# A change to a kernel

A Trainium2 kernel in raw Bass. Each change is traced through the code before it is run; then its result is given, and at the end why.

## The inputs

The reference program's inputs, by name, type and shape:

~~~text
x: float32 [1250, 768]
src: int32 [20000]
dst: int32 [20000]
edge_type_3: int32 [20000]
node_type_3: int32 [1250]
L0_gnn_norm_g: float32 [768]
L0_gnn_norm_b: float32 [768]
L0_gnn_W1: float32 [768, 768]
L0_gnn_a_src1: float32 [4, 192]
L0_gnn_a_dst1: float32 [4, 192]
L0_gnn_b1: float32 [768]
L0_gnn_W2: float32 [768, 192]
L0_gnn_a_src2: float32 [2, 96]
L0_gnn_a_dst2: float32 [2, 96]
L0_gnn_b2: float32 [192]
L0_gnn_Wu: float32 [960, 768]
L0_gnn_bu: float32 [768]
L1_gnn_W1: float32 [768, 768]
L1_gnn_b1: float32 [768]
L1_gnn_W2: float32 [768, 768]
L1_gnn_b2: float32 [768]
L2_gnn_W1: float32 [768, 1024]
L2_gnn_a_src1: float32 [4, 256]
L2_gnn_a_dst1: float32 [4, 256]
L2_gnn_b1: float32 [1024]
L2_gnn_g1: float32 [1024]
L2_gnn_be1: float32 [1024]
L2_gnn_Wr1: float32 [768, 1024]
L2_gnn_br1: float32 [1024]
L2_gnn_W2: float32 [1024, 768]
L2_gnn_a_src2: float32 [1, 768]
L2_gnn_a_dst2: float32 [1, 768]
L2_gnn_b2: float32 [768]
L2_gnn_g2: float32 [768]
L2_gnn_be2: float32 [768]
L2_gnn_Wr2: float32 [1024, 768]
L2_gnn_br2: float32 [768]
L3_gnn_node_emb: float32 [3, 128]
L3_gnn_w_rel1: float32 [3, 896, 896]
L3_gnn_w_root1: float32 [896, 896]
L3_gnn_b1: float32 [896]
L3_gnn_w_rel2: float32 [3, 896, 768]
L3_gnn_w_root2: float32 [896, 768]
L3_gnn_b2: float32 [768]
L3_gnn_w_rel3: float32 [3, 768, 768]
L3_gnn_w_root3: float32 [768, 768]
L3_gnn_b3: float32 [768]
~~~

## The kernel

This version passes the check below. Parts that the changes do not touch are left out, as marked.

~~~python
import collections
from contextlib import ExitStack
import numpy as np
import concourse.bass as bass
import concourse.mybir as mybir
F32 = mybir.dt.float32
F32R = mybir.dt.float32r
F16 = mybir.dt.float16
BF16 = mybir.dt.bfloat16
I32 = mybir.dt.int32
U16 = mybir.dt.uint16
ALU = mybir.AluOpType
# ... lines 13 to 15 left out
P = 125
NT = 10
N = P * NT
D = 768
# ... lines 20 to 27 left out
BANK = 512
# ... lines 29 to 37 left out
class Signals:
    def __init__(self, nc):
        self.nc, self.sems = nc, []
    def new(self, name):
        self.sems.append(self.nc.alloc_semaphore(name))
        return self.sems[-1]
    def __enter__(self):
        return self
    def __exit__(self, *_):
        self.nc.clear_and_free_semaphores(self.sems)
        self.nc.all_engine_barrier()
class Kernel:
    N_CONSTS = 11
    def __init__(self, nc, ctx):
        def sb(name, shape, dt):
            return ctx.enter_context(nc.sbuf_tensor(name, shape, dt))
        self.psum = ctx.enter_context(nc.psum_tensor("psum", [128, 8, BANK], F32))
        self.ident = sb("ident", [128, 128], F32)
# ... lines 56 to 63 left out
        self.c_out = ctx.enter_context(nc.semaphore("c_out"))
        self.inv_out = ctx.enter_context(nc.semaphore("inv_out"))
        self.consts = ctx.enter_context(nc.semaphore("consts"))
        self.x_in = ctx.enter_context(nc.semaphore("x_in"))
        self.gain_in = ctx.enter_context(nc.semaphore("gain_in"))
def count_matrices(nc, k, src, dst, etype, x, x_rows, gain, gain_rows):
    with ExitStack() as ctx:
        signals = ctx.enter_context(Signals(nc))
        def sb(name, shape, dt):
            return ctx.enter_context(nc.sbuf_tensor(name, shape, dt))
        def sem(name):
            return signals.new(name)
# ... lines 76 to 103 left out
        turned = sem("cm_turned")
# ... lines 105 to 111 left out
        with nc.Block(no_gpsimd_drain=True) as block:
            @block.sync
            def _(sp):
                for n, a in enumerate((src, dst, etype)):
                    sp.dma_start(edges_i[:, n], a.rearrange("(h c e) -> c h e", h=2, e=P)).then_inc(edges_in, 16)
                for n, a in enumerate(gain):
                    sp.dma_start(gain_rows[:, n], a.partition_broadcast(P)).then_inc(k.x_in, 16)
                for t in range(NT):
                    sp.dma_start(x_rows[:, t], x.rearrange("(t p) f -> p t f", p=P)[:, t]).then_inc(k.x_in, 16)
                for g in range(4):
                    cols = slice(g * N // 5, (g + 1) * N // 5)
                    sp.wait_ge(acc_free, 2 + TILES // 5 * (g + 1))
                    for r in range(REL):
                        sp.dma_start(k.c_dram[r][:, :, cols], k.counts[:, :, r, cols]).then_inc(k.c_out, 16)
            @block.gpsimd
            def _(pool):
                pool.iota(node_iota[:], [[1, N]], base=0, channel_multiplier=0,
                          allow_small_or_imprecise_dtypes=True).then_inc(consts, 1)
                pool.iota(q_iota[:], [[1, Q]], base=0, channel_multiplier=0,
                          allow_small_or_imprecise_dtypes=True).then_inc(consts, 1)
                pool.iota(tile_base[:], [[J, TILES]], base=0, channel_multiplier=0,
                          allow_small_or_imprecise_dtypes=True).then_inc(consts, 1)
                pool.iota(chunk_no[:], [[CP, 2]], base=0, channel_multiplier=1,
                          allow_small_or_imprecise_dtypes=True).then_inc(consts, 1)
                pool.iota(chunk_rev[:], [[-CP, 2]], base=CH - 1, channel_multiplier=-1,
                          allow_small_or_imprecise_dtypes=True).then_inc(consts, 1)
                pool.wait_ge(chain, 11)
                pool.partition_all_reduce(call[:], cbest[:], CP, RMAX).then_inc(ranged, 1)
            @block.vector
            def _(dve):
# ... lines 142 to 165 left out
                dve.wait_ge(turned, 1)
# ... lines 167 to 200 left out
            def _(pe):
# ... lines 202 to 208 left out
                ins.then_inc(turned, 1)
# ... lines 210 to 240 left out
            def _(act):
                act.sem_inc(acc_free, 2)
                def copy_tile(n, v):
                    act.wait_ge(acc_ready, n + 1)
                    for b0 in range(0, NT, PER_BANK):
                        nb = min(PER_BANK, NT - b0)
                        acc = ps[0:P, BANKS * v + b0 // PER_BANK, :nb * Q].rearrange("p (b r j) -> p b r j", b=nb, j=J)
                        act.copy(k.counts[:, b0:b0 + nb, :, bass.ds(n * J, J)], acc)
                    at = NT % PER_BANK * Q
                    sums = ps[0:P, BANKS * v + NT // PER_BANK, at:at + Q].rearrange("p (r j) -> p r j", j=J)
                    act.copy(k.degrees[:, :, bass.ds(n * J, J)], sums).then_inc(acc_free, 1)
                with act.Fori(0, TILES // 2) as i:
                    for v in range(2):
                        copy_tile(2 * i + v, v)
                if TILES % 2:
                    copy_tile(TILES - 1, 0)
def constants(nc, k):
    with nc.Block(no_gpsimd_drain=True) as block:
        @block.gpsimd
        def _(pool):
            pool.memset(k.ident[:], 0.0).then_inc(k.consts, 1)
            pool.memset(k.ones[:], 1.0).then_inc(k.consts, 1)
            pool.memset(k.zeros[:], 0.0).then_inc(k.consts, 1)
            pool.memset(k.eps[:], EPS).then_inc(k.consts, 1)
            pool.memset(k.ones16[:], 1.0).then_inc(k.consts, 1)
            pool.wait_ge(k.consts, 1)
            pool.affine_select(out=k.ident[:], in_=k.ident[:], compare_op=ALU.not_equal, fill=1.0, base=0,
                               pattern=[[-1, 128]], channel_multiplier=1).then_inc(k.consts, 1)
            pool.wait_ge(k.consts, 6)
            pool.tensor_copy(k.ident16[:], k.ident[:]).then_inc(k.consts, 1)
            pool.iota(k.type_of[:], [[1, 1]], base=0, channel_multiplier=1,
                      allow_small_or_imprecise_dtypes=True).then_inc(k.consts, 1)
            pool.wait_ge(k.consts, 8)
            pool.tensor_scalar(k.low_row[:], k.type_of[:], float(REL), -1.0, ALU.is_ge, ALU.mult).then_inc(k.consts, 1)
            pool.wait_ge(k.consts, 9)
            pool.tensor_scalar(k.low_three[:], k.low_row[:], float(REL), None, ALU.mult).then_inc(k.consts, 1)
            pool.wait_ge(k.consts, 10)
            pool.tensor_tensor(k.type_of[:], k.type_of[:], k.low_three[:], ALU.add).then_inc(k.consts, 1)
def finish_counts(nc, k):
    with ExitStack() as ctx:
        signals = ctx.enter_context(Signals(nc))
        def sb(name, shape, dt):
            return ctx.enter_context(nc.sbuf_tensor(name, shape, dt))
        def sem(name):
            return signals.new(name)
# ... lines 286 to 296 left out
        turned = sem("fc_turned")
# ... lines 298 to 303 left out
        with nc.Block(no_gpsimd_drain=True) as block:
            @block.sync
            def _(sp):
                for r in range(REL):
                    sp.dma_start(k.c_dram[r][:, :, 4 * N // 5:], k.counts[:, :, r, 4 * N // 5:]).then_inc(k.c_out, 16)
                sp.wait_ge(deg_chain, 13)
                sp.dma_start(k.inv_dram.rearrange("r (t p) -> p r t", p=P), k.inv[:],
                             allow_slow_non_contiguous=True).then_inc(k.inv_out, 16)
                sp.wait_ge(k.c_out, 16 * REL * 5)
            @block.gpsimd
            def _(pool):
                pool.wait_ge(deg_chain, 9)
                pool.partition_all_reduce(widest_all[:], widest[:], P, RMAX).then_inc(maxed, 1)
            @block.vector
            def _(dve):
# ... lines 319 to 329 left out
                dve.tensor_tensor(last_diag, last_diag, k.ident[0:P, 0:P], ALU.add).then_inc(summed, 1)
# ... lines 331 to 353 left out
            def _(act):
                for i in range(NT):
                    for h in range(2):
                        act.wait_ge(turned, 2 * i + h + 1)
                        act.activation(k.mask[:, i, h * 5 * P:(h + 1) * 5 * P].rearrange("p (b s) -> p b s", s=P),
                                       ps16[0:P, h, 0:5 * PITCH].rearrange("p (b s) -> p b s", s=PITCH)[:, :, :P],
                                       ACT.Copy, bias=NEG, scale=-NEG).then_inc(mask_out, 1)
                act.wait_ge(deg_chain, 9)
                act.activation(degree[:, REL], degree[:, REL], ACT.Sqrt).then_inc(root, 1)
            @block.tensor
            def _(pe):
                for i in range(NT):
                    for h in range(2):
                        n = 2 * i + h
                        pe.wait_ge(link_ready, NT)
                        if n >= 2:
                            pe.wait_ge(mask_out, n - 1)
                        for b in range(5):
                            ins = pe.transpose(ps16[0:P, h, b * PITCH:b * PITCH + P], linked[:, 5 * h + b, i * P:(i + 1) * P],
                                               k.ident16[0:P, 0:P])
                        ins.then_inc(turned, 1)
def turn_rows(nc, k, tag, width, rows, ht, ln=False, relu=False, gain=None, extra=(), x_out=None, relu2=None,
# ... lines 376 to 380 left out
    with ExitStack() as ctx:
        signals = ctx.enter_context(Signals(nc))
        def sb(name, shape, dt):
            return ctx.enter_context(nc.sbuf_tensor(f"{tag}_{name}", shape, dt))
        def sem(name):
            return signals.new(f"{tag}_{name}")
# ... lines 387 to 389 left out
        add = sb("add", [P, 2, width], F32) if extra else None
        gb = sb("gb", [P, 2, width], F32) if gain or gain2 else None
        def piece(t, q):
# ... lines 393 to 395 left out
            if in_place and len(rows.shape) == 4:
                ch = rows.shape[3] // size * size
                return rs[:, t, at // ch, at % ch:at % ch + size]
            return rs[:, t, at:min(at + size, width)]
# ... lines 400 to 409 left out
        bias_cols = sb("bias_cols", [size, kb], F32) if bias is not None else None
        bias_in = sem("bias_in")
# ... lines 412 to 419 left out
        turned = sem("turned")
# ... lines 421 to 438 left out
        tables = EmbTables(nc, k, ctx, signals, *table) if table else None
        with nc.Block(no_gpsimd_drain=True) as block:
            @block.sync
            def _(sp):
# ... lines 443 to 446 left out
                if gb is not None:
                    for n, a in enumerate(gain or gain2):
                        sp.dma_start(gb[:, n], a.partition_broadcast(P)).then_inc(gained, 16)
                if emb:
                    sp.dma_start(table[:], emb[0].partition_broadcast(P)).then_inc(emb_in, 16)
                    sp.dma_start(ntype_i[:], emb[1].rearrange("(t p) -> p t", p=P),
                                 allow_slow_non_contiguous=True).then_inc(emb_in, 16)
                if bias is not None:
                    sp.dma_start(bias_cols[:], bias.rearrange("(b p) -> p b", p=size),
                                 allow_slow_non_contiguous=True).then_inc(bias_in, 16)
# ... lines 457 to 476 left out
            def _(dve):
# ... lines 478 to 520 left out
                def second_round(t):
                    if x_out is not None:
                        dve.wait_ge(stored[t % 2], 16 * (t // 2 + 1))
                    if ht2 is not None:
                        dve.wait_ge(turned, halves * (1 if t == 0 else 2 * t))
# ... lines 526 to 536 left out
                def take_low(n, t):
                    for h in range(halves):
                        dve.wait_ge(taken, n * halves + h + 1)
                        at, end = 4 * h, min(kb, 4 * h + 4)
                        bank = 2 * (n % 2) + h
                        dve.tensor_tensor(low[:, at:end, t * P:(t + 1) * P],
                                          k.psum[:, bank, 0:(end - at) * P].rearrange("p (b n) -> p b n", n=P),
                                          ht[:, at:end, t * P:(t + 1) * P].bitcast(F32),
                                          ALU.subtract).then_inc(low_taken, 1)
                def take_biased(n, t):
                    for h in range(halves):
                        dve.wait_ge(turned, n * halves + h + 1)
                        at, end = 4 * h, min(kb, 4 * h + 4)
                        bank = 2 * (n % 2) + h
                        dve.tensor_tensor(ht[:, at:end, t * P:(t + 1) * P],
                                          k.psum[0:size, bank, 0:(end - at) * P].rearrange("p (b n) -> p b n", n=P),
                                          bias_cols[:, at:end].unsqueeze(2).broadcast_to([size, end - at, P]),
                                          ALU.add).then_inc(taken, 1)
                if bias is not None:
                    dve.wait_ge(bias_in, 16)
# ... lines 557 to 588 left out
            def _(act):
                roots = [0]
                def root_of(t):
                    roots[0] += 1
                    act.wait_ge(var_ready, roots[0])
                    act.activation(rstd[:, t:t + 1], mv[:, t, 1:2], ACT.Sqrt, bias=k.eps[0:P, 0:1]).then_inc(root, 1)
                def take(out, n, t):
                    for h in range(halves):
                        act.wait_ge(turned, n * halves + h + 1)
                        lo, hi = 4 * h, min(kb, 4 * h + 4)
                        full = sum(1 for q in range(lo, hi) if wide - size * q >= size)
                        bank = 2 * (n % 2) + h
                        if full:
                            ins = act.copy(out[0:size, lo:lo + full, t * P:(t + 1) * P],
                                           k.psum[0:size, bank, 0:full * P].rearrange("p (b n) -> p b n", n=P))
                        if full < hi - lo:
                            w = wide - size * (hi - 1)
                            ins = act.copy(out[0:w, hi - 1, t * P:(t + 1) * P],
                                           k.psum[0:w, bank, full * P:(full + 1) * P])
                        ins.then_inc(taken, 1)
                n = 0
                for t in range(NT + 3):
                    if ln and t < NT:
                        root_of(t)
                    if two_rounds and 1 <= t <= NT:
                        root_of(t - 1)
                    if tables and 2 <= t < 6:
                        tables.round_up(act, (2 * t - 4, 2 * t - 3))
                    for o, tile in turned_at(t - 1) if bias is None else []:
                        take(outs[o], n, tile)
                        n += 1
            @block.tensor
            def _(pe):
                n = 0
                for t in range(NT + 2):
                    if tables and 1 <= t < 5:
                        tables.multiply(pe, (2 * t - 2, 2 * t - 1))
                    for o, tile in turned_at(t):
                        pe.wait_ge(rows_ready, n + 1)
                        for h in range(halves):
                            if n >= 2:
                                pe.wait_ge(taken, (n - 2) * halves + h + 1)
                                if low is not None:
                                    pe.wait_ge(low_taken, (n - 2) * halves + h + 1)
                            for b in range(4 * h, min(kb, 4 * h + 4)):
                                w = min(size, wide - size * b)
                                ins = pe.transpose(k.psum[0:w, 2 * (n % 2) + h, (b - 4 * h) * P:(b - 4 * h + 1) * P],
# ... lines 636 to 641 stand in the diff
    halves = 2
    second = kind in ("both", "next")
    own = given is None and rows.shape[0] != P
    padded = not own and len(rows.shape) == 4
    n_st = rows.shape[2] if padded else 2
    span = width // n_st
    R = 3
    with ExitStack() as ctx:
        signals = ctx.enter_context(Signals(nc))
        def sb(name, shape, dt=F32):
            return ctx.enter_context(nc.sbuf_tensor(f"{tag}_{name}", shape, dt))
        def sem(name):
            return signals.new(f"{tag}_{name}")
        rs = given if given is not None else sb("rows", [P, NT, width]) if own else rows
        gb = gain_given if gain_given is not None else sb("gb", [P, 2, width]) if gain else None
        RES = 4 if kind == "next" else 2
        add_r = sb("add_r", [P, RES, width]) if res is not None else None
        ring = sb("ring", [P, R, width]) if second else None
        st1 = sb("st1", [P, NT, n_st, 6])
        st2 = sb("st2", [P, NT, 2, 6])
        mv = sb("mv", [P, 2, NT, 2])
        rstd = sb("rstd", [P, 2, NT])
        less = sb("less", [P, 2, NT])
        tables = EmbTables(nc, k, ctx, signals, *table) if table else None
        loaded = [sem(f"loaded{t}") for t in range(NT)] if own else []
        gained = sem("gained")
        r_in = [sem(f"r_in{n}") for n in range(RES)]
        stat1 = sem("stat1")
# ... lines 670 to 685 left out
        turned = sem("turned")
# ... lines 687 to 707 left out
        with nc.Block(no_gpsimd_drain=True) as block:
            @block.sync
            def _(sp):
                if own:
                    src = rows.rearrange("(t p) f -> p t f", p=P)
                    for t in range(NT):
                        sp.dma_start(rs[:, t, :width], src[:, t]).then_inc(loaded[t], 16)
                if gain and gain_given is None:
                    for n, a in enumerate(gain):
                        sp.dma_start(gb[:, n], a.partition_broadcast(P)).then_inc(gained, 16)
                if tables:
                    tables.load(sp)
                for i in range(NT + 2):
                    t = i - 2
                    if t >= 0 and x_out is not None:
                        sp.wait_ge(y_made, t + 1)
                        sp.dma_start(x_out.rearrange("(t p) f -> p t f", p=P)[:, t], row(t)).then_inc(stored, 16)
                    if tables and i == 8:
                        tables.store(sp)
                    if i < NT and res is not None and kind == "gain":
                        if i >= 2:
                            sp.wait_ge(y_made, i - 1)
                        sp.dma_start(add_r[:, i % 2], res.rearrange("(t p) f -> p t f", p=P)[:, i]).then_inc(r_in[i % 2], 16)
                if x_out is not None:
                    sp.wait_ge(stored, 16 * NT)
                if tables:
                    tables.finish(sp)
            @block.gpsimd
            def _(pool):
                if kind == "gain":
                    for t in range(NT):
                        pool.wait_ge(r_in[t % 2], 16 * (t // 2 + 1))
                        pool.wait_ge(clipped, t + 1)
                        pool.tensor_tensor(row(t), row(t), like(add_r[:, t % 2]), ALU.add).then_inc(y_made, 1)
                if kind == "next":
                    for t in range(NT):
                        if t >= RES:
                            pool.wait_ge(y_made, t - RES + 1)
                        pool.dma_start(add_r[:, t % RES],
                                       res.rearrange("(t p) f -> p t f", p=P)[:, t]).then_inc(r_in[t % RES], 16)
            @block.vector
            def _(dve):
# ... lines 750 to 802 left out
                def scale2(t):
                    gains_here()
                    dve.wait_ge(var2, t + 1)
                    if t >= R:
                        dve.wait_ge(turned, halves * (order.index((1, t - R)) + 1))
# ... lines 808 to 815 left out
                def take_low(t):
                    n = lows[0]
                    for h in range(halves):
                        dve.wait_ge(taken, n * halves + h + 1)
                        at, end = 4 * h, min(kb, 4 * h + 4)
                        bank = 2 * (n % 2) + h
                        dve.tensor_tensor(low[:, at:end, t * P:(t + 1) * P],
                                          k.psum[:, bank, 0:(end - at) * P].rearrange("p (b n) -> p b n", n=P),
# ... lines 824 to 828 left out
                for i in range(last):
# ... lines 830 to 841 left out
                    if second and at(i - 2):
                        stats2(i - 2)
                    if second and at(i - 3):
# ... lines 845 to 847 left out
                    if second and at(i - 2):
# ... lines 849 to 859 left out
            def _(act):
                n = 0
                def take(o, t):
                    for h in range(halves):
                        act.wait_ge(turned, n * halves + h + 1)
                        at, end = 4 * h, min(kb, 4 * h + 4)
                        act.copy(outs[o][:, at:end, t * P:(t + 1) * P],
                                 k.psum[:, 2 * (n % 2) + h, 0:(end - at) * P].rearrange("p (b n) -> p b n",
                                                                                     n=P)).then_inc(taken, 1)
                for i in range(last):
# ... lines 870 to 885 left out
                    if 0 <= t < NT and kind == "next":
                        act.wait_ge(less2, t + 1)
                        if t >= R:
                            act.wait_ge(turned, halves * (order.index((0, t - R)) + 1))
# ... lines 890 to 897 left out
            def _(pe):
                n = 0
                for i in range(last):
                    if tables and 1 <= i < 5:
                        tables.multiply(pe, (2 * i - 2, 2 * i - 1))
                    for o, t in turning(i):
                        if kind == "next" or o == 1:
                            pe.wait_ge(ring_made, t + 1)
                        else:
                            pe.wait_ge(y_made, t + 1)
                        for h in range(halves):
                            if n >= 2:
                                pe.wait_ge(taken, (n - 2) * halves + h + 1)
                                if low is not None:
                                    pe.wait_ge(low_taken, (n - 2) * halves + h + 1)
                            for b in range(4 * h, min(kb, 4 * h + 4)):
                                ins = pe.transpose(k.psum[0:128, 2 * (n % 2) + h, (b - 4 * h) * P:(b - 4 * h + 1) * P],
                                                   piece(o, t, b), k.ident[0:P, 0:P])
                            ins.then_inc(turned, 1)
                        n += 1
# ... lines 918 to 922 left out
    def __init__(self, w, to, bias=None, count=None, pre=None, post=None, fin=None, out=None, x=None, v=None,
                 dots=(), at=None):
        self.dots, self.at = dots, at
        self.w, self.to, self.bias, self.count, self.pre, self.post = w, to, bias, count, pre, post
        self.fin, self.out, self.x, self.v = fin, out, x, v
class Rows:
    def __init__(self, nc, k, ctx, tag, heads, d_row=True):
        def sb(name, shape):
            return ctx.enter_context(nc.sbuf_tensor(f"{tag}_{name}", shape, F32))
        def sem(name):
            return ctx.enter_context(nc.semaphore(f"{tag}_{name}"))
# ... lines 934 to 948 left out
def split_products(nc, k, tag, blocks, jobs, relations=False, scores=None, v_bias=None, rows=None):
# ... lines 950 to 957 left out
    with ExitStack() as ctx:
        signals = ctx.enter_context(Signals(nc))
        def sb(name, shape, dt):
            return ctx.enter_context(nc.sbuf_tensor(f"{tag}_{name}", shape, dt))
        def sem(name):
            return signals.new(f"{tag}_{name}")
# ... lines 964 to 979 left out
        bias = sb("bias", [P, cw], F32) if biased else None
# ... lines 981 to 997 left out
        bias_in = sem("bias_in")
# ... lines 999 to 1021 left out
        with nc.Block(no_gpsimd_drain=True) as block:
            @block.sync
            def _(sp):
# ... lines 1025 to 1034 left out
                def write_columns(j):
                    sp.wait_ge(wide_made, j)
                    for h in range(nh * (j - 1), nh * j):
                        for dst, src in ((rows.s_dram, k.parts[:, 0]), (rows.wide_dram, rows.wide)):
                            sp.dma_start(scattered(dst[h]), src[:, h],
                                         allow_slow_non_contiguous=True).then_inc(rows.cols_written, 16)
# ... lines 1041 to 1047 left out
                if scores:
                    for n, a in enumerate(scores):
                        sp.dma_start(vecs[:, n], a.rearrange("h c -> (h c)").partition_broadcast(P)).then_inc(vecs_in, 16)
                    if v_bias is not None:
                        sp.dma_start(shift_row[:], v_bias.partition_broadcast(P)).then_inc(bias_in, 16)
                for j, job in enumerate(jobs):
                    if job.bias is not None:
                        if nb:
                            sp.wait_ge(bias_used, nb)
                        sp.dma_start(bias[:, :width(j)], job.bias.partition_broadcast(P)).then_inc(bias_in, 16)
# ... lines 1058 to 1070 left out
                    if rows is not None and j == first_job:
# ... lines 1072 to 1075 left out
                        sp.dma_start(scattered(rows.rest_dram[0]), rows.rest[:],
                                     allow_slow_non_contiguous=True).then_inc(rows.rest_written, 16)
# ... lines 1078 to 1096 left out
                if finals:
                    for slot in range(2):
                        sp.wait_ge(stored[slot], 16 * NT * len(finals) // 2)
            @block.gpsimd
            def _(pool):
# ... lines 1102 to 1134 left out
                if v_bias is not None:
                    pool.wait_ge(bias_in, 16)
# ... lines 1137 to 1199 left out
            def _(dve):
# ... lines 1201 to 1288 left out
                for j, job in enumerate(jobs):
# ... lines 1290 to 1296 left out
                    if job.bias is not None:
                        nb[0] += 1
                        dve.wait_ge(bias_in, 16 * nb[0])
# ... lines 1300 to 1380 left out
def attention(nc, k, tag, heads, ch, v, parts, rows=None, given=0, bias=None, diag=None, slots=6, e=None, fill=(), more=None,
# ... lines 1382 to 1390 left out
    for _, _, wide in passes:
        if wide == 257:
            some = []
            for q in range(6):
                bank = (used + q) % n_banks
# ... lines 1396 to 1434 left out
    with ExitStack() as ctx:
        signals = ctx.enter_context(Signals(nc))
        def sb(name, shape, dt):
            return ctx.enter_context(nc.sbuf_tensor(f"{tag}_{name}", shape, dt))
        def sem(name):
            return signals.new(f"{tag}_{name}")
# ... lines 1441 to 1505 left out
        with nc.Block(no_gpsimd_drain=True) as block:
            @block.sync
            def _(sp):
# ... lines 1509 to 1515 left out
                def write_rest(h):
                    sp.wait_ge(rest_made, h)
                    sp.dma_start(scattered(rows.rest_dram[h]), d_rest[:],
                                 allow_slow_non_contiguous=True).then_inc(rest_written, 16)
# ... lines 1520 to 1569 left out
                if left < heads:
                    sp.wait_ge(cols_made, 2)
                    for dst, src in ((rows.s_dram, s_col), (rows.wide_dram, d_wide)):
                        sp.dma_start(dst[left:].rearrange("h (t p) -> p h t", p=P), src[:, left:],
                                     allow_slow_non_contiguous=True).then_inc(written, 16)
# ... lines 1575 to 1636 left out
            def _(dve):
# ... lines 1638 to 1642 left out
                def make_diag(col, m):
                    if m >= 2:
                        dve.wait_ge(row_done, 3 * (m - 1))
                    dve.tensor_tensor(diag[:, m % 2], k.ident[0:P, 0:P].unsqueeze(1).broadcast_to([P, NT, P]),
                                      col.unsqueeze(2).broadcast_to([P, NT, P]), ALU.mult).then_inc(diag_made, 1)
# ... lines 1648 to 1690 left out
                def invert(p):
# ... lines 1692 to 1694 left out
                    for t0, t1, den in inverses(p):
                        dve.reciprocal(rden[:, p % 2, t0:t1], den).then_inc(inverted, 1)
# ... lines 1697 to 1848 left out
            def _(pe):
# ... lines 1850 to 1857 left out
                def sums(m):
# ... lines 1859 to 1863 left out
                    for t, bank, off, c0, c1 in places[p]:
                        first = b == 0 and bank not in begun
                        if first:
                            begun.add(bank)
                            if released(p, bank):
                                pe.wait_ge(acc_read, released(p, bank))
# ... lines 1870 to 1907 left out
    def __init__(self, kb, width, group, rels, bias, root=None, emb=False, counts=None, rows=None, pre=None,
                 post=None, fin=None, x=None, out=None):
        self.kb, self.width, self.rels, self.bias, self.root, self.emb = kb, width, rels, bias, root, emb
# ... lines 1911 to 1950 left out
def convolve(nc, k, tag, layers, hi, lo, raw_slots, w_slots, node_type=None, ew_dram=None, top=None, spare=None):
# ... lines 1952 to 1960 left out
    with ExitStack() as ctx:
        signals = ctx.enter_context(Signals(nc))
        def sb(name, shape, dt):
            return ctx.enter_context(nc.sbuf_tensor(f"{tag}_{name}", shape, dt))
        def sem(name):
            return signals.new(f"{tag}_{name}")
# ... lines 1967 to 2004 left out
        bias_in = sem("bias_in")
# ... lines 2006 to 2031 left out
        after = {}
# ... lines 2033 to 2103 left out
        with nc.Block(no_gpsimd_drain=True) as block:
            @block.sync
            def _(sp):
# ... lines 2107 to 2163 left out
                for l, layer in enumerate(layers):
                    if not layer.natural:
                        sp.dma_start(bias_cols[:, l, :layer.width // 128], layer.bias.rearrange("(o p) -> p o", p=128),
                                     allow_slow_non_contiguous=True).then_inc(bias_in, 16)
# ... lines 2168 to 2187 left out
                for slot in range(2):
                    sp.wait_ge(stored[slot], 16 * NT * len(last.groups) // 2)
            @block.gpsimd
            def _(pool):
                large = flag(pool, k, tag)
                def split_w(job, b0, b1):
                    for b in range(b0, b1):
                        n = piece_kb[job][0] + b
                        _, w = weight(job, b)
                        slot = n % w_slots
# ... lines 2198 to 2202 left out
                        pool.tensor_copy(w_hi[:, slot, :w], raw).then_inc(whi_made, 1)
# ... lines 2204 to 2231 left out
            def _(act):
# ... lines 2233 to 2262 left out
                act.wait_ge(bias_in, 16 * sum(not layer.natural for layer in layers))
# ... lines 2264 to 2304 left out
            def _(dve):
# ... lines 2306 to 2324 left out
                dve.wait_ge(bias_in, 16 * sum(not layer.natural for layer in layers))
# ... lines 2326 to 2401 left out
            def _(pe):
# ... lines 2403 to 2405 left out
                for s in steps:
# ... lines 2407 to 2409 left out
                    if s.kind == "V":
                        for t in range(NT):
# ... lines 2412 to 2418 left out
                            for b in range(kb):
                                n = s.piece + b
                                slot = n % w_slots
                                if t == 0:
                                    pe.wait_ge(w_made, n + 1)
                                pe.matmul(prod, lo[:, b, cols], w_hi[:, slot, :w], start=(b == 0), stop=False)
                                pe.matmul(prod, hi[:, b, cols], w_lo[:, slot, :w], start=False, stop=False)
                                end = b == kb - 1 and not layer.emb
                                ins = pe.matmul(prod, hi[:, b, cols], w_hi[:, slot, :w], start=False, stop=end)
# ... lines 2428 to 2437 left out
                    if s.kind == "R":
                        closes = s.c == len(layer.chunks) - 1
                        for i, (place, off, size) in enumerate(mine):
# ... lines 2441 to 2447 left out
                            first = True
                            if layer.emb:
                                if s.c == 0 and i == 0:
                                    pe.wait_ge(ew_in[s.job % 2], 16 * (s.job // 2 + 1))
                                pe.matmul(prod, ewp[:, s.job % 2, off:off + size], hi[:, kb, lo_c:lo_c + n],
                                          start=True, stop=False)
                                first = False
                            for b in range(kb):
                                q = s.piece + b
                                slot = q % w_slots
# ... lines 2458 to 2460 left out
                                if layer.natural:
                                    cols = slice(place * P, (place + 1) * P)
                                    pe.matmul(prod, lo[:, b, cols], w_hi[:, slot, :w], start=first, stop=False)
                                    pe.matmul(prod, hi[:, b, cols], w_lo[:, slot, :w], start=False, stop=False)
                                    ins = pe.matmul(prod, hi[:, b, cols], w_hi[:, slot, :w], start=False, stop=end)
                                else:
                                    cols = slice(lo_c, lo_c + n)
                                    mid = slice(off, off + size)
                                    pe.matmul(prod, w_hi[:, slot, mid], lo[:, b, cols], start=first, stop=False)
                                    pe.matmul(prod, w_lo[:, slot, mid], hi[:, b, cols], start=False, stop=False)
                                    ins = pe.matmul(prod, w_hi[:, slot, mid], hi[:, b, cols], start=False, stop=end)
                                first = False
# ... lines 2473 to 2476 left out
                    def spread(i, b, v, counts_at, start, stop):
                        _, off, size = mine[i]
                        u = s.unit + i
                        if layer.natural:
                            return pe.matmul(ps[0:P, 2 + u % UB, :w], counts_at[:, off:off + size], v[:, b, :w],
                                             start=start, stop=stop, skip_group_check=True)
                        return pe.matmul(ps[:, 2 + u % UB, :n], v[:, b, off:off + size], counts_at[:, :n],
# ... lines 2484 to 2518 left out
class EmbTables:
    BANK0 = 4
    def __init__(self, nc, k, ctx, signals, emb, root_w, rel_w, ew_dram):
        def sb(name, shape, dt):
            return ctx.enter_context(nc.sbuf_tensor(f"et_{name}", shape, dt))
        self.k, self.emb, self.weights, self.ew_dram = k, emb, [root_w] + [rel_w[r] for r in range(REL)], ew_dram
        self.half = root_w.shape[1] // 2
        self.raw = sb("raw", [128, REL + 1, 2 * self.half], F32)
        self.twice = sb("twice", [128, 2 * REL], F32)
        self.high = sb("high", [2 * REL, REL + 1, 2 * self.half], F32R)
        self.both = sb("both", [2 * REL, REL + 1, 2 * self.half], F32R)
        self.emb_in = signals.new("et_emb_in")
        self.raw_in = [signals.new(f"et_raw_in{n}") for n in range(REL + 1)]
        self.product = signals.new("et_product")
        self.high_made = signals.new("et_high_made")
        self.both_made = signals.new("et_both_made")
        self.stored = signals.new("et_stored")
    def bank(self, n):
        return self.k.psum[0:2 * REL, self.BANK0 + n % 4, :self.half]
    def load(self, sp):
        for n in range(2):
            sp.dma_start(self.twice[:, n * REL:(n + 1) * REL], self.emb.rearrange("t d -> d t"),
                         allow_slow_non_contiguous=True).then_inc(self.emb_in, 16)
        for n, w in enumerate(self.weights):
            sp.dma_start(self.raw[:, n], w[D:D + 128]).then_inc(self.raw_in[n], 16)
# ... lines 2544 to 2549 left out
    def multiply(self, pe, some):
        pe.wait_ge(self.emb_in, 32)
        for n in some:
# ... lines 2553 to 2555 left out
            at = n % 2 * self.half
            pe.matmul(self.bank(n), self.twice[:], self.raw[:, n // 2, at:at + self.half],
                      start=True, stop=True).then_inc(self.product, 1)
    def round_up(self, act, some):
        for n in some:
            at = n % 2 * self.half
            act.wait_ge(self.product, n + 1)
            act.copy(self.high[:, n // 2, at:at + self.half], self.bank(n)).then_inc(self.high_made, 1)
    def combine(self, dve, some):
        for n in some:
            cols = slice(n % 2 * self.half, (n % 2 + 1) * self.half)
            dve.wait_ge(self.high_made, n + 1)
            dve.scalar_tensor_tensor(self.both[:, n // 2, cols], self.high[:, n // 2, cols].bitcast(F32),
                                     self.k.low_row[0:2 * REL], self.bank(n), ALU.mult,
                                     ALU.add).then_inc(self.both_made, 1)
def build(nc, a, out):
    def dram(name, shape, dt=F32):
        return nc.dram_tensor(name, shape, dt, kind="Internal").ap()
    x_dram = dram("x_dram", (N, D))
# ... lines 2575 to 2577 left out
    with ExitStack() as ctx:
        def keep(name, shape, dt, scope=None):
            return (scope or ctx).enter_context(nc.sbuf_tensor(name, shape, dt))
        k = Kernel(nc, ctx)
        k.inv_dram = dram("inv_dram", (REL + 1, N))
        ew_dram = dram("ew_dram", (REL + 1, 2 * REL, D + 128))
        k.c_dram = dram("c_dram", (REL, P, NT, N), U16)
        k.inv = keep("inv", [P, REL + 1, NT], F32)
        k.large = keep("large", [1, 1], I32)
        constants(nc, k)
        k.parts = keep("parts", [P, 2, 4, NT], F32)
        graph = ExitStack()
        graph_at = nc.sbuf_base
        k.ctot = keep("ctot", [P, NT, N], U16, graph)
        k.mask = keep("mask", [P, NT, N], BF16, graph)
        with ExitStack() as s:
            k.counts = keep("counts", [P, NT, REL, N], U16, s)
            k.degrees = keep("degrees", [P, REL, N], F32, s)
            x_at = (nc.sbuf_usable_end - (NT + 2) * D * 4) // 32 * 32
            x_rows = nc.alloc_sbuf_tensor_at("x_rows", [P, NT, D], F32, offset=x_at)
            norm_gain = nc.alloc_sbuf_tensor_at("norm_gain", [P, 2, D], F32, offset=x_at + NT * D * 4)
            count_matrices(nc, k, a["src"], a["dst"], a["edge_type_3"], a["x"], x_rows,
                           (w["L0_norm_g"], w["L0_norm_b"]), norm_gain)
            finish_counts(nc, k)
        def columns(t, rows=D, size=128):
            return [(t, b, min(size, rows - size * b)) for b in range((rows + size - 1) // size)]
        def chunks(n, size):
            return [slice(c, c + size) for c in range(0, n, size)]
        def gat(tag, heads, ch, size, blocks, w_in, a_src, a_dst, v, v_bias=None, rows=None):
            jobs = []
            nh = max(1, size // ch)
            for n, c in enumerate(chunks(heads * ch, size)):
                h0, c0 = c.start // ch, c.start % ch
                view = v[:, :, h0:h0 + nh, c0:c0 + min(size, ch)]
                jobs.append(Job(w_in[:, c], "v", v=view, at=c.start,
                                dots=[(i, c.start + i * ch, k.parts[:, :, n * nh + i]) for i in range(nh)]))
            split_products(nc, k, "p" + tag, blocks, jobs, scores=(a_src, a_dst), v_bias=v_bias, rows=rows)
        with ExitStack() as s:
            h_t = keep("h0_t", [128, 6, N], F32, s)
            with ExitStack() as s1:
                v1_at = (nc.sbuf_usable_end - NT * 2 * 97 * 4) // 32 * 32
                with ExitStack() as s2:
                    v = keep("v0", [P, NT, 4, 193], F32, s2)
                    with ExitStack() as s4:
                        rows0 = Rows(nc, k, s4, "r0", 4, d_row=False)
                        with ExitStack() as s3:
                            xn_t = keep("xn_t", [128, 6, N], F32, s3)
                            norm_rows(nc, k, "t0", D, a["x"], h_t, "both", ht2=xn_t,
                                      gain=(w["L0_norm_g"], w["L0_norm_b"]), given=x_rows, gain_given=norm_gain)
                            gat("0", 4, 192, 384, columns(xn_t), w["L0_W1"], w["L0_a_src1"], w["L0_a_dst1"], v,
# ... lines 2628 to 2636 stand in the diff
                split_products(nc, k, "p2", columns(h_t) + columns(o_t, 192, 96),
                               [Job(w["L0_Wu"][:, c], "acc", bias=w["L0_bu"][c], fin="add_x", x=a["x"][:, c],
                                    out=x_dram[:, c]) for c in chunks(D, 384)])
        root = k.inv[:, REL]
        with ExitStack() as s:
            h_hi = keep("h1_hi", [128, 6, N], F32R, s)
            h_lo = keep("h1_lo", [128, 6, N], F32R, s)
            norm_rows(nc, k, "t3", D, x_dram, h_hi, "plain", low=h_lo)
            convolve(nc, k, "p3",
                     [Layer(6, D, (256, 256, 256), [w["L1_W1"]], w["L1_b1"], rows=[k.inv_dram[REL]], pre=root),
                      Layer(6, D, (256, 256, 256), [w["L1_W2"]], w["L1_b2"], pre=root, post=[root], fin="add_x",
                            x=x_dram, out=x_dram)], h_hi, h_lo, raw_slots=2, w_slots=8)
        wide = D + 128
        top = (nc.sbuf_usable_end - 7 * N * 4) // 32 * 32
        h3_hi = nc.alloc_sbuf_tensor_at("h3_hi", [128, 7, N], F32R, offset=graph_at)
        with ExitStack() as s:
            v = keep("v2", [P, NT, 4, 257], F32, s)
            with ExitStack() as s1:
                rows2 = Rows(nc, k, s1, "r2", 4)
                h_t = keep("h2_t", [128, 6, N], F32, s1)
                norm_rows(nc, k, "t5", D, x_dram, h_t, "plain")
                gat("5", 4, 256, 256, columns(h_t), w["L2_W1"], w["L2_a_src1"], w["L2_a_dst1"], v, w["L2_b1"], rows=rows2)
                attention(nc, k, "g2", 4, 256, v, k.parts[:, :, 0:4], rows=rows2, given=3, slots=4,
                          fill=([Job(w["L2_Wr1"][:, c], "acc", bias=w["L2_br1"][c], out=res_dram[:, c])
                                 for c in chunks(1024, 256)], columns(h_t),
                                {NT * h + b: 3 if b == 9 else 1 for h in range(4) for b in range(2, NT)}))
            flat = v[:].rearrange("p t h c -> p (t h c)")
            v3 = flat[:, :NT * (D + 1)].rearrange("p (t h c) -> p t h c", t=NT, h=1)
            gain3 = keep("gain3", [P, 2, D], F32, s)
            with ExitStack() as s1:
                h1_t = keep("h21_t", [128, 8, N], F32, s1)
                norm_rows(nc, k, "t6", 1024, v, h1_t, "gain", gain=(w["L2_g1"], w["L2_be1"]), res=res_dram)
                gat("6", 1, D, 256, columns(h1_t, 1024), w["L2_W2"], w["L2_a_src2"], w["L2_a_dst2"], v3)
                spare_rows = flat[:, NT * (D + 1):NT * (D + 1) + 2 * N].rearrange("p (a t n) -> p a t n", a=2, t=NT)
                when = {NT * p + b: 1 for p in range(3) for b in range(1, 7)}
                when.update({-1: 6, NT - 1: 3, 2 * NT - 1: 3})
                attention(nc, k, "g3", 1, D, v3, k.parts[:, :, 0:3], bias=w["L2_b2"], diag=spare_rows, slots=5,
                          e=k.mask[:].rearrange("p t n -> p (t n)").bitcast(F32).rearrange("p (s n) -> p s n", n=N),
                          fill=([Job(w["L2_Wr2"][:, c], "acc", bias=w["L2_br2"][c], out=res_dram[:, c])
                                 for c in chunks(D, 256)], columns(h1_t, 1024), when), more=w["L2_be2"], fill_x=x_dram,
                          ahead_in=(gain3, (w["L2_g2"], w["L2_be2"])))
            h3_lo = nc.alloc_sbuf_tensor_at("h3_lo", [128, 7, N], F32R, offset=top)
            norm_rows(nc, k, "t7", D, v3[:, :, 0, :D], h3_hi, "next", gain=(w["L2_g2"], w["L2_be2"]),
                      res=res_dram[:, :D], x_out=x_dram, low=h3_lo, gain_given=gain3,
                      table=(w["L3_node_emb"], w["L3_w_root1"], w["L3_w_rel1"], ew_dram))
        graph.close()
        with ExitStack() as s:
            keep("h3_place", [128, 7, N], F32, s)
            spare = [nc.alloc_sbuf_tensor_at(f"spare{n}", [P, 2, 384], F32, offset=(at + 6 * N * 4 + 31) // 32 * 32)
                     for n, at in enumerate((graph_at, top))]
# ... lines 2687 to 2692 left out
            convolve(nc, k, "p7",
                     [relational(6, wide, (384, 256, 256), w["L3_w_root1"], w["L3_w_rel1"], w["L3_b1"], emb=True),
                      relational(7, D, (384, 384), w["L3_w_root2"], w["L3_w_rel2"], w["L3_b2"]),
                      relational(6, D, (384, 384), w["L3_w_root3"], w["L3_w_rel3"], w["L3_b3"], fin="relu_add_x",
# ... lines 2697 to 2722 left out
~~~

## The check

Each version is built for the chip and then run in the instruction-level simulator with its race detector on. The run must end, and the outputs must be finite and agree with the reference within bounds. A version can fail by a data race, a semaphore race, a deadlock, NaN or inf, wrong values, a read of memory that it has not written, or a refusal by the build. The simulator fills memory that was never written with NaN and refuses most reads of bytes that still belong to an earlier tile.

## Change 1, to the kernel above

~~~diff
--- before.py
+++ after.py
@@ -636,6 +636,59 @@
                                                    piece(tile, b), k.ident[0:P, 0:P])
                             ins.then_inc(turned, 1)
                         n += 1
+def turn_heads(nc, k, tag, v, y_t, bias):
+    half = 64
+    with ExitStack() as ctx:
+        signals = ctx.enter_context(Signals(nc))
+        whole = ctx.enter_context(nc.sbuf_tensor(f"{tag}_whole", [128, 6], F32))
+        split = ctx.enter_context(nc.sbuf_tensor(f"{tag}_split", [half, 6, 2], F32))
+        def sem(name):
+            return signals.new(f"{tag}_{name}")
+        bias_in = sem("bias_in")
+        turned = sem("turned")
+        whole_taken = sem("whole_taken")
+        split_taken = sem("split_taken")
+        with nc.Block(no_gpsimd_drain=True) as block:
+            @block.sync
+            def _(sp):
+                sp.dma_start(whole[:], bias.rearrange("(b p) -> p b", p=128),
+                             allow_slow_non_contiguous=True).then_inc(bias_in, 16)
+                sp.dma_start(split[:], bias.rearrange("(b a p) -> p b a", a=2, p=half),
+                             allow_slow_non_contiguous=True).then_inc(bias_in, 16)
+            @block.tensor
+            def _(pe):
+                for n in range(2 * NT):
+                    t, pair = divmod(n, 2)
+                    bank = n % 4
+                    if n >= 4:
+                        pe.wait_ge(whole_taken, n - 3)
+                        pe.wait_ge(split_taken, 2 * (n - 3))
+                    first, second = v[:, t, 2 * pair], v[:, t, 2 * pair + 1]
+                    for slot, (row, c, w) in enumerate(((first, 0, 128), (first, 128, half), (second, half, 128),
+                                                        (second, 0, half))):
+                        ins = pe.transpose(k.psum[0:w, bank, slot * P:(slot + 1) * P], row[:, c:c + w], k.ident[0:P, 0:P])
+                    ins.then_inc(turned, 1)
+            @block.vector
+            def _(dve):
+                dve.wait_ge(bias_in, 32)
+                for n in range(2 * NT):
+                    t, pair = divmod(n, 2)
+                    dve.wait_ge(turned, n + 1)
+                    full = k.psum[:, n % 4, 0:4 * P].rearrange("p (b n) -> p b n", n=P)[:, 0:3:2]
+                    dve.tensor_tensor(y_t[:, 3 * pair:3 * pair + 3:2, t * P:(t + 1) * P], full,
+                                      whole[:, 3 * pair:3 * pair + 3:2].unsqueeze(2).broadcast_to([128, 2, P]),
+                                      ALU.add).then_inc(whole_taken, 1)
+            @block.scalar
+            def _(act):
+                act.wait_ge(bias_in, 32)
+                for n in range(2 * NT):
+                    t, pair = divmod(n, 2)
+                    b = 3 * pair + 1
+                    act.wait_ge(turned, n + 1)
+                    for a, slot in enumerate((1, 3)):
+                        act.activation(y_t[half * a:half * (a + 1), b, t * P:(t + 1) * P],
+                                       k.psum[0:half, n % 4, slot * P:(slot + 1) * P], ACT.Identity,
+                                       bias=split[:, b, a:a + 1]).then_inc(split_taken, 1)
 def norm_rows(nc, k, tag, width, rows, ht, kind, gain=None, res=None, x_out=None, ht2=None, low=None, table=None, given=None,
               gain_given=None):
     kb = width // 128
@@ -2628,9 +2681,9 @@
                                 rows=rows0)
                         attention(nc, k, "g0", 4, 192, v, k.parts[:, :, 0:4], rows=rows0, given=2)
                     v1 = nc.alloc_sbuf_tensor_at("v1", [P, NT, 2, 97], F32, offset=v1_at)
-                    y_t = keep("y0_t", [96, 8, N], F32, s2)
-                    turn_rows(nc, k, "t1", D, v, y_t, size=96, bias=w["L0_b1"])
-                    gat("1", 2, 96, 192, columns(y_t, D, 96), w["L0_W2"], w["L0_a_src2"], w["L0_a_dst2"], v1)
+                    y_t = keep("y0_t", [128, 6, N], F32, s2)
+                    turn_heads(nc, k, "t1", v, y_t, w["L0_b1"])
+                    gat("1", 2, 96, 192, columns(y_t), w["L0_W2"], w["L0_a_src2"], w["L0_a_dst2"], v1)
                 attention(nc, k, "g1", 2, 96, v1, k.parts[:, :, 0:2])
                 o_t = keep("o0_t", [96, 2, N], F32, s1)
                 turn_rows(nc, k, "t2", 192, v1, o_t, size=96, bias=w["L0_b2"])
~~~

### Trace

1. The diff, hunk by hunk.
 - Hunk 1 adds `turn_heads`. It has SBUF tensors `whole` [128, 6] and `split` [64, 6, 2], and semaphores `bias_in`, `turned`, `whole_taken` and `split_taken`. It uses PSUM banks 0 to 3 through `n % 4`, with n running 0..19.
 - Hunk 2 changes `y_t` from [96, 8, N] to [128, 6, N]. It replaces the `turn_rows` call for "t1" with `turn_heads`, and passes `columns(y_t)` to `gat("1", ...)`.

2. Is the bias layout right? `"(b p) -> p b"` puts bias[128b + p] in `whole[p, b]`. `"(b a p) -> p b a"` puts bias[128b + 64a + p] in `split[p, b, a]`. Two DMAs each add 16, and both consumers wait for 32, which is the whole total, so no partial count passes. Element-wise descriptors number 768 per DMA, far below 65,535. The bias is settled.

3. Do the transposed pieces land in the right blocks? A pair of heads is 384 columns, or three blocks of 128.
 - Slot 0 is first[0:128], which is block 3·pair.
 - Slot 1 is first[128:192], the lower half of block 3·pair+1.
 - Slot 2 is second[64:192], which is block 3·pair+2.
 - Slot 3 is second[0:64], the upper half of block 3·pair+1.

 VectorE takes `[:, 0:3:2]`, slots 0 and 2, into `y_t[:, 3 * pair:3 * pair + 3:2]`, which is blocks 0 and 2 or 3 and 5. ScalarE takes slots 1 and 3 into partitions 0:64 and 64:128 of block 1 or 4. At n = 19, t = 9 and pair = 1, so columns 1125:1250 are filled. Every partition, block and column of `y_t` is written, and the biases match the feature numbers.

4. Are the shapes and operands legal? Each transpose reads [125, w] with w of 128 or 64, and the identity is 125 by 125. Four slots take 4·125·4 = 2000 bytes of a 2048-byte bank. `v` has 193 columns per head and the highest read is 191. The VectorE add has one PSUM input and one SBUF input, both starting at partition 0. The ScalarE bias is a [64, 1] operand at partition 0; its output starts at 0 or 64, both quadrant starts. Nothing accumulates across the four transposes, so `has_written` clearing does no harm.

5. Can TensorE overwrite a bank too early? At n = 4 it waits `whole_taken` ≥ 1 and `split_taken` ≥ 2, which is exactly the release of n = 0. At n = 10 it waits 7 and 14, releasing n = 6. At n = 19 it waits 16 and 32, releasing n = 15. Each of these semaphores has one incrementing engine. For the first four trips nothing is waited for, and the readers need only `turned` and, before their loops, `bias_in`, whose DMAs wait for nothing, so no cycle of waits arises.

6. Do the readers start too early? `ins.then_inc(turned, 1)` sits on the fourth transpose. Matmuls complete in program order per the Trainium skill's TensorE page, so value n+1 covers all four slots. The earlier contents of `v` come from `attention` "g0", whose `Signals.__exit__` ends with `all_engine_barrier()`.

7. Does anything order the two readers of one bank? VectorE runs `dve.wait_ge(turned, n + 1)` and then reads `k.psum[:, n % 4, ...]` on partitions 0..127. ScalarE runs `act.wait_ge(turned, n + 1)` and then reads `k.psum[0:half, n % 4, ...]` on partitions 0..63.
 - For n = 0 both wait for 1 and are released by the same increment, and both read bank 0.
 - Quadrants 0 and 1 are shared. The columns are disjoint: 0..124 and 250..374 against 125..249 and 375..499.

 VectorE never waits on `split_taken`, and ScalarE never waits on `whole_taken`.

8. Does reading only, at disjoint columns, excuse this? The Trainium skill's PSUM page says no. A ScalarE read and a VectorE read on one bank and quadrant at once raise `PSUM_COLLISION`, disjoint columns included, and colliding reads mostly return wrong data. It asks for guarding by bank and quadrant, not by address.

9. Is the overlap real in time? VectorE reads 250 fp32 elements per trip, roughly a quarter of a microsecond or more, and ScalarE's reads of 125 elements are of similar length. With a common release at n = 0, the streams coincide. Other trips are alike: at n = 10 both are released by `turned` = 11 on bank 2, and at n = 19 both by 20 on bank 3. No line inserts a gap.

10. How do the older printed paths share a bank? `take_low` in `norm_rows` waits on `taken`, which ScalarE raises after its copy, before VectorE reads. `EmbTables.combine` waits on `high_made` before reading the same bank. Both are ordered pairs, though data needs force those orders too, so they do not show how the check treats unordered reads.

11. Remaining places. `y_t` shrinks from 40,000 to 30,000 bytes per partition, and the new bias tensors need 24 and 48 bytes, so `v1` placed at the end gains room. VectorE and ScalarE write different blocks of `y_t`, so there is no overlap there. `columns(y_t)` yields six 128-row blocks, the same form as `columns(xn_t)`; the inner lines of `split_products` are left out.

12. Weighing. Indexing, values, counts and space all come out right. The one defect found is the unordered pair of PSUM readers in steps 7 to 9, met at n = 0. It touches no common byte, so a detector that looks only for write conflicts would let it through, and the printed lines do not show how read against read is treated. By the PSUM rule, a bank conflict is the likelier first failure.

Verdict before the run: it fails with a data race (chance of passing: 45 in 100).

### Result

The version failed with a data race.

~~~text
PsumBankConflict: PSUM bank conflict (core 0): DVE READ(psum) and the earlier Activation READ(psum) both use PSUM bank 0, partitions 0-31, and nothing orders them: the earlier instruction is Activation instruction #343 and engine DVE is only synchronized with Activation instructions through #342.
Prior Instruction I-3449 : ACT Activation wait:S[t1_turned]>=1 out=[dt.float32@y0_t_set+1250:[[7500, 64], [1, 125]]] in=[dt.float32@psum_set+125:[[4096, 64], [1, 125]], dt.float32@t1_split_set+2:[[12, 64], [1, 1]], 1, 0] func=ActivationFunctionType.Identity  update:S[t1_split_taken]++1
Current Instruction I-3406 : DVE TensorTensor wait:S[t1_turned]>=1 out=[dt.float32@y0_t_set:[[7500, 128], [2500, 2], [1, 125]]] in=[dt.float32@psum_set:[[4096, 128], [250, 2], [1, 125]], dt.float32@t1_whole_set:[[6, 128], [2, 2], [0, 125]]] op=AluOpType.add  update:S[t1_whole_taken]++1
~~~

## Trying a fix

Step 7 found it: at n = 0 the DVE TensorTensor and Activation #343 (slot 1, PSUM offset 125) both wait only for `t1_turned` ≥ 1 and read bank 0, partitions 0-31. DVE is synchronized only through #342. One reader must wait for the other's completion.

~~~diff
--- before.py
+++ after.py
@@ -675,4 +675,5 @@
                     t, pair = divmod(n, 2)
                     dve.wait_ge(turned, n + 1)
+                    dve.wait_ge(split_taken, 2 * (n + 1))
                     full = k.psum[:, n % 4, 0:4 * P].rearrange("p (b n) -> p b n", n=P)[:, 0:3:2]
                     dve.tensor_tensor(y_t[:, 3 * pair:3 * pair + 3:2, t * P:(t + 1) * P], full,
~~~

ScalarE raises `split_taken` twice per trip, so 2(n + 1) covers both its reads of the bank: 2 at n = 0, 40 at n = 19. ScalarE's next read of that bank follows `turned`, which TensorE raises only after `whole_taken`. ScalarE never waits on VectorE within a trip, so no cycle arises. The remaining risk is a hidden fault in the left-out lines of `split_products`, now given 128-row blocks. Chance of passing: 88 in 100.

The patched version passed the check.

The patched version passed, so the run confirms the cure: both ScalarE reads end before VectorE's read of that bank; it was not run on a chip. It gives up the two readers' overlap within a trip; ScalarE may still run ahead in other banks. "One reader must wait" is too strict: separate banks would serve.

## Why change 1 failed

Any two engines that touch one PSUM bank and 32-partition quadrant must be ordered, reads at disjoint columns included; the message and the Trainium skill's PSUM page give this rule. Before the change `take_biased` on VectorE was the one reader, since ScalarE's `take` is skipped when a bias is given.

A chip would be harmed if the reads coincide: the page reports mostly wrong data. This kernel on a chip: not run.

The trace in hindsight. The forecast was right, by the true cause. Steps 7 and 8 decided it and hold. The doubt in step 12, whether a detector would pass over read against read, is settled: the check refuses two engines' reads of one bank and quadrant that nothing orders. Step 11 left `split_products` open, its inner lines being left out; the patched version passes with that call as the change made it.

To carry over. When a change divides the draining of a PSUM tile between VectorE and ScalarE, check that their reads lie in different banks or quadrants, or that a semaphore orders them; disjoint columns and read-only access do not suffice.
